# A change to a kernel

A Trainium2 kernel in raw Bass. Each change is traced through the code before it is run; then its result is given, and at the end why.

## The inputs

From the reference program:

~~~python
kernel_name = 'mk_adaln_d1_jaxref_r8_92ca05'
_drawn_inputs = setup_inputs
def setup_inputs(seed: int=0):
    np.random.seed(seed)
    _w = jnp.asarray
    def _L0_attn_setup():
        import jax, jax.numpy as jnp
        import numpy as np
        D_MODEL = 128
        NUM_HEADS = 16
        HEAD_DIM = D_MODEL // NUM_HEADS
        key = jax.random.key(seed)
        ks = jax.random.split(key, 5)
        B, S = (1, 512)
        scale = 0.02
        return {'x': jax.random.normal(ks[0], (B, S, D_MODEL), dtype=jnp.float32), 'w_q': jax.random.normal(ks[1], (D_MODEL, D_MODEL), dtype=jnp.float32) * scale, 'w_k': jax.random.normal(ks[2], (D_MODEL, D_MODEL), dtype=jnp.float32) * scale, 'w_v': jax.random.normal(ks[3], (D_MODEL, D_MODEL), dtype=jnp.float32) * scale, 'w_o': jax.random.normal(ks[4], (D_MODEL, D_MODEL), dtype=jnp.float32) * scale}
    _L0_attn_in = _L0_attn_setup()
    def _L0_ffn_setup():
        import jax, jax.numpy as jnp
        import numpy as np
        SL, BS, HS, FF, E, TOPK = (256, 2, 128, 512, 8, 2)
        key = jax.random.key(seed)
        ks = jax.random.split(key, 6)
        T = SL * BS
        x = jax.random.normal(ks[0], (SL, BS, HS), jnp.float32)
        scores = jax.random.uniform(ks[1], (T, E), jnp.float32)
        expert_weights = jax.random.uniform(ks[2], (T, TOPK), jnp.float32)
        expert_indices = jax.random.randint(ks[3], (T, TOPK), 0, E, jnp.int32)
        w1 = jax.random.normal(ks[4], (E, HS, FF), jnp.float32) * (1.0 / np.sqrt(HS))
        w2 = jax.random.normal(ks[5], (E, FF, HS), jnp.float32) * (1.0 / np.sqrt(FF))
        bias = jnp.zeros((HS,), jnp.float32)
        return dict(x=x, scores=scores, expert_weights=expert_weights, expert_indices=expert_indices, w1=w1, w2=w2, bias=bias)
    _L0_ffn_in = _L0_ffn_setup()
    _L0_c = _w((lambda *s: np.random.randn(*s).astype(np.float32) * 0.05)(2, 128))
    _L0_wmod = _w((lambda *s: np.random.randn(*s).astype(np.float32) * 0.05)(128, 6 * 128) * 128 ** (-0.5))
    _d = {'L0_attn_x': _L0_attn_in['x'], 'L0_attn_w_q': _L0_attn_in['w_q'], 'L0_attn_w_k': _L0_attn_in['w_k'], 'L0_attn_w_v': _L0_attn_in['w_v'], 'L0_attn_w_o': _L0_attn_in['w_o'], 'L0_ffn_scores': _L0_ffn_in['scores'], 'L0_ffn_expert_weights': _L0_ffn_in['expert_weights'], 'L0_ffn_expert_indices': _L0_ffn_in['expert_indices'], 'L0_ffn_w1': _L0_ffn_in['w1'], 'L0_ffn_w2': _L0_ffn_in['w2'], 'L0_ffn_bias': _L0_ffn_in['bias'], 'L0_c': _L0_c, 'L0_wmod': _L0_wmod}
    _x0 = _d['L0_attn_x']
    _d['L0_attn_x'] = jax.random.normal(jax.random.fold_in(jax.random.key(seed), 1), (2, 1024, 128), dtype=_x0.dtype)
    del _x0
    return _d
def setup_inputs(seed=0):
    import zlib
    import numpy as np
    out = dict(_drawn_inputs(seed))
    spreads = {'L0_ffn_bias': (0.0, 0.317)}
    factors = {'L0_attn_w_q': 8.0, 'L0_attn_w_k': 8.0, 'L0_attn_w_v': 8.0, 'L0_attn_w_o': 8.0}
    for name, (base, spread) in spreads.items():
        noise = np.random.default_rng([zlib.crc32(name.encode()), seed]).standard_normal(out[name].shape)
        drawn = base * np.exp(spread * noise) if base else spread * noise
        out[name] = jnp.asarray(drawn.astype(out[name].dtype))
    for name, factor in factors.items():
        out[name] = (out[name] * factor).astype(out[name].dtype)
    return out
~~~

## The kernel

This version passes the check below. Parts that the changes do not touch are left out, as marked.

~~~python
from contextlib import ExitStack
import concourse.bass as bass
from concourse import mybir
F32 = mybir.dt.float32
BF16 = mybir.dt.bfloat16
I32 = mybir.dt.int32
ALU = mybir.AluOpType
ACT = mybir.ActivationFunctionType
AX = mybir.AxisListType
P = 128
EPS = 1e-5
def adaln_block(nc, x, w_q, w_k, w_v, w_o, expert_weights, expert_indices, w1, w2, bias, c, wmod, out):
    B, S, D = x.shape
    H, HD = 16, 8
    assert D == P and H * HD == D
    T = B * S
    NT = T // P
    TB = S // P
    CH = 512
    NCH = T // CH
    CT = CH // P
    E, _, FF = w1.shape
    FT, TOPK = expert_indices.shape
    assert FT == CH
    FB = FF // P
    PARTS = 3
    TERMS = 6
    ROWS = TERMS * HD
    MROWS = 2
    HG = 64
    QH = 4
    G = B * H // QH
    HALVES = S // CH
    U = G * HALVES
    SLOTS = 4
    KT = S // P
    VC = HD + 1
    SCALE = float(HD) ** -0.5
    XB = KT * QH
    MT = QH * CT
    CHAIN = 11
    RSQRT_BITS = 0x5F3759DF
    WARM = 40
    PRING = 4
    ctx = ExitStack()
    with ctx:
        def sb(name, shape, dt=F32):
            return ctx.enter_context(nc.sbuf_tensor(name, shape, dt))
        def sem(name):
            return ctx.enter_context(nc.semaphore(name))
        q_rows = nc.dram_tensor("q_rows", [B * H, ROWS, S], BF16).ap()
        k_rows = nc.dram_tensor("k_rows", [B * H, ROWS, S], BF16).ap()
        gate_rows = nc.dram_tensor("gate_rows", [E, FT], F32).ap()
# ... lines 54 to 69 left out
        gbb_tok = sb("gbb_tok", [P, B, D])
        ident = sb("ident", [P, P])
        ident_b = sb("ident_b", [P, P], BF16)
        ones = sb("ones", [P, P])
        bn = sb("bn", [P, NT, 6])
        mv = sb("mv", [P, NT, 2])
        ve = sb("ve", [P, NT])
        sd = sb("sd", [P, NT])
        rs = sb("rs", [P, 4, NT])
        split = sb("split", [P, NCH, 2, PARTS, CH], BF16)
        resid = sb("resid", [P, 4, CH])
        v_all = sb("v_all", [P, G, KT, QH, VC])
        v_st = sb("v_st", [P, 2, KT, QH, VC])
        q_buf = [sb(f"q_buf{n}", [P, 2, CH], BF16) for n in range(SLOTS)]
        k_buf = [sb(f"k_buf{n}", [P, QH, S], BF16) for n in range(2)]
        negmax = sb("negmax", [P, 2, CT, 2])
        one_rows = sb("one_rows", [MROWS, 2, S], BF16)
        zero_rows = sb("zero_rows", [MROWS, 2, CH], BF16)
        zeros = sb("zeros", [P, CT, 2])
        mparts = sb("mparts", [P, 2, CT, 2, MROWS], BF16)
        mrow_sb = [sb(f"mrow_sb{n}", [2 * MROWS, CH], BF16) for n in range(2)]
        probs = sb("probs", [P, PRING, QH, CH])
        o_sb = sb("o_sb", [P, CH])
        o_rec = sb("o_rec", [P, CT, QH])
        heads = sb("heads", [P, B, HALVES, CT, D])
        heads_t = sb("heads_t", [P, NCH, CH])
        idx_i = sb("idx_i", [P, CT, TOPK], I32)
        idx_f = sb("idx_f", [P, CT, TOPK])
        ew = sb("ew", [P, CT, TOPK])
        hit = sb("hit", [P, E, CT, TOPK])
        gate = sb("gate", [P, CT, E])
        gate_t = sb("gate_t", [E, FT])
        gate_b = sb("gate_b", [P, E, FT])
        h2_t = sb("h2_t", [P, FT])
        w1_sb = [sb(f"w1_sb{n}", [P, FF]) for n in range(2)]
        w2_sb = [sb(f"w2_sb{n}", [P, FB, D]) for n in range(2)]
        act = sb("act", [P, 2, FT])
        acg = sb("acg", [P, 2, FT])
        y_t = sb("y_t", [P, FT])
        credit = sb("credit", [P, 3])
        res = x_sb
        ps = ctx.enter_context(nc.psum_tensor("ps", [P, 8, 512], F32))
        row_scores = [ps[:, 0:2, :], ps[:, 2:4, :]]
        acc = ps[:, 6, :]
        misc = ps[:, 7, :]
        names = ["c_in", "c_turned", "wts_in", "wo_in", "wmod_in", "small_in", "ident_made", "fills_made", "k_filled", "q_cleared", "v_ones", "ones_made", "ident_cleared", "part_low2",
                 "w_turned", "w_turned_sb", "silu", "silu_dve", "mod_mm", "mod_made", "gates_made", "wo_made", "wo_turned",
                 "wo_turned_sb", "stats", "var_ready", "sd_ready", "rstd", "xn_made", "xn_turned", "h_made",
                 "qk_mm", "v_mm", "part_high", "resid_made", "part_mid", "part_low", "v_made", "q_spilled",
                 "k_spilled", "v_staged", "gate_made", "gate_turned", "gate_t_sb", "gate_spilled", "gate_b_in",
                 "gbb_made", "gates_turned", "gbb_tok_made", "x_biased",
                 "row_mm", "max_done", "max_split", "m_turned", "m_copied", "m_rows_a", "m_rows_b",
                 "col_mm", "exp_done", "value_mm", "acc_copied", "o_turned", "o_rec_made", "o_made",
                 "hd_turned", "hd_sb", "proj_mm", "x1_made", "st2", "var2", "sd2", "rstd2", "xn2", "xn2_turned", "h2_made",
                 "w1_in0", "w1_in1", "w2_in0", "w2_in1", "ff1_mm", "gelu_done", "gated", "ff2_mm", "y_sb", "y_turned",
                 "y_added", "stored"]
        s = {n: sem(n) for n in names}
        x_in = [sem(f"x_in{n}") for n in range(NCH)]
        q_in = [sem(f"q_in{n}") for n in range(SLOTS)]
        spilled = [sem(f"spilled{n}") for n in range(8)]
        v_in = [sem(f"v_in{n}") for n in range(2)]
        k_in = [sem(f"k_in{n}") for n in range(2)]
        block = ctx.enter_context(nc.Block())
        x_rows = x.rearrange("b (t p) d -> p (b t) d", p=P)
        out_rows = out.rearrange("b (t p) d -> p (b t) d", p=P)
        q_write = q_rows.rearrange("(b h) (d t) n -> b (h d) t n", b=B, t=TERMS)
        k_write = k_rows.rearrange("(b h) (d t) n -> b (h d) t n", b=B, t=TERMS)
        STEPS = SLOTS * KT
        PROJ = [(0, 1, 4), (0, 0, 5), (1, 1, 0), (1, 0, 6), (2, 1, 5), (3, 1, 4), (2, 0, 5), (3, 0, 4)]
        NP0 = 4
        V_BANK = [7, 4, 6, 6]
        T_BANK = [2, 3, 6, 6]
        PIECES = {-22: ("proj", 4), -21: ("turn", 3), -20: ("proj", 5), -19: ("proj", 6), -16: ("proj", 7),
                  -15: ("value", 2), -14: ("value", 3), -13: ("clear", 0), -4: ("gates", 0), -3: ("gate rows", 0)}
        PREPARE = {-12: 0, -11: 1, -10: 2, -9: 3, -8: 4, -7: 5, -6: 6}
        TAIL = STEPS - LEAD_ROW + 1
        TAIL_PIECES = {TAIL: ("turn", 0), TAIL + 1: ("proj", 0), TAIL + 3: ("turn", 1), TAIL + 4: ("proj", 1),
                       TAIL + 5: ("norm", 0), TAIL + 7: ("turn", 2), TAIL + 8: ("proj", 2)}
        def col_bank(i, q, j):
            return (4, 5, 0, 1)[j] if in_tail(i, q) else 4 + j % 2
        def in_tail(i, q):
            return type(i) is int and i > 0 and q >= TAIL
        def tail_piece(i, q):
            return TAIL_PIECES.get(q, (None, 0)) if in_tail(i, q) else (None, 0)
        def stream(i, q, lead):
            n = q + lead
            unit = i * SLOTS + n // KT
            if n < 0 or (type(unit) is int and unit >= U):
                return None
            return unit, n // KT % SLOTS, n % KT
        def start_of(i, q, lead):
            found = stream(i, q, lead)
            return found if found is not None and found[2] == 0 else None
        def pipeline(eng, step):
            for q in range(-LEAD_ROW, 0):
                step(0, q)
            with eng.Fori(0, U // SLOTS - 1) as i:
                for q in range(STEPS):
                    step(i, q)
            for q in range(STEPS):
                step(U // SLOTS - 1, q)
        def spill(eng, n, ready):
            chunk, is_k, _ = PROJ[n]
            b, at = chunk // HALVES, (chunk % HALVES) * CH
            for at_term, k, part in ((0, 3, 0), (3, 2, 1), (5, 1, 2)) if is_k else ((5, 1, 0), (3, 2, 1), (0, 3, 2)):
                if ready[part]:
                    eng.wait_ge(*ready[part])
                if is_k:
                    src = split[:, chunk, 1, part:part + 1, :].to_broadcast([P, k, CH])
                else:
                    src = split[:, chunk, 0, 0:k, :]
                eng.dma_start((k_write if is_k else q_write)[b][:, at_term:at_term + k, at:at + CH], src).then_inc(spilled[n], 16)
        def load_q(eng, buf, g, half, first=False):
            for par in range(2):
                src = q_rows.rearrange("(g r two) w n -> g two w r n", r=2, two=2)[g, par][:, :, half * CH:(half + 1) * CH]
                eng.dma_start(q_buf[buf][HG * par:HG * par + ROWS, :, :], src).then_inc(q_in[buf], 16)
                if not first:
                    eng.dma_start(q_buf[buf][HG * par + ROWS:HG * par + ROWS + MROWS, :, :], zero_rows[:, :, :]).then_inc(q_in[buf], 16)
        def load_k(eng, buf, g):
            for par in range(2):
                src = k_rows.rearrange("(g r two) w n -> g two w r n", r=2, two=2)[g, par]
                eng.dma_start(k_buf[buf][HG * par:HG * par + ROWS, par::2, :], src).then_inc(k_in[buf], 16)
        def stage_values(eng, buf, g):
            eng.dma_start(v_st[:, buf, :, :, :], v_all[:, g, :, :, :]).then_inc(v_in[buf], 16)
        def send_max_rows(eng, v_next, buf, pair):
            eng.wait_ge(s["m_copied"], 2 * v_next - 1 + pair)
            for par in range(2):
                eng.dma_start(q_buf[buf][HG * par + ROWS:HG * par + ROWS + MROWS, pair, :],
                              mrow_sb[pair][MROWS * par:MROWS * par + MROWS, :]).then_inc(
                                  s["m_rows_b" if pair else "m_rows_a"], 16)
        @block.sync
        def _(sp):
# ... lines 202 to 234 left out
            def step(i, q):
                if type(i) is int and i > 0 and q == TAIL:
                    sp.wait_ge(s["gate_spilled"], 16)
                    sp.dma_start(gate_b[:, :, :], gate_rows.rearrange("(o e) t -> o e t", o=1).to_broadcast([P, E, FT])).then_inc(s["gate_b_in"], 16)
                    for n in range(2):
                        sp.dma_start(w1_sb[n][:, :], w1_v[:, n, :]).then_inc(s[f"w1_in{n}"], 16)
                        sp.dma_start(w2_sb[n][:, :, :], w2_v[:, n, :, :]).then_inc(s[f"w2_in{n}"], 16)
                if start_of(i, q, LEAD_MA):
                    u, t, _ = stream(i, q, LEAD_MA)
                    send_max_rows(sp, u + 1, t, 0)
                if start_of(i, q, LEAD_MB):
                    u, t, _ = stream(i, q, LEAD_MB)
                    send_max_rows(sp, u + 1, t, 1)
                if type(i) is int and q == -12:
                    for n in range(4, 8):
                        spill(sp, n, [(s["part_low2"], n - 3), None, None])
# ... lines 251 to 255 left out
                load = start_of(i, q, LEAD_LOAD)
                if load and not (type(load[0]) is int and load[0] < SLOTS):
                    u, t, _ = load
                    g = i * 2 + (q + LEAD_LOAD) // KT // 2
                    sp.wait_ge(s["col_mm"], (u - 3) * XB)
                    load_q(sp, t, g, t % 2)
                    if t % 2 == 0:
                        sp.wait_ge(s["col_mm"], (u - 2) * XB)
                        load_k(sp, t // 2, g)
                load = start_of(i, q, LEAD_LOAD_V)
                if load and load[1] % 2 == 0 and not (type(load[0]) is int and load[0] < SLOTS):
                    u, t, _ = load
                    sp.wait_ge(s["value_mm"], PRING + KT * (u - 2))
                    stage_values(sp, t // 2, i * 2 + (q + LEAD_LOAD_V) // KT // 2)
            pipeline(sp, step)
            for n in range(1, NCH):
# ... lines 272 to 283 left out
        def _(pool):
# ... lines 285 to 300 left out
            def low2(n):
                chunk, is_k, _ = PROJ[n]
                pool.wait_ge(s["part_mid"], n + 1)
                pool.tensor_tensor(split[:, chunk, is_k, 2, :], resid[:, n % 4, :], split[:, chunk, is_k, 1, :],
                                   ALU.subtract).then_inc(s["part_low2"], 1)
            def split_max(v_next, pair):
                pool.wait_ge(s["max_done"], 2 + MT * (v_next - 1) + (pair + 1) * MT // 2)
                pool.tensor_tensor(mparts[:, pair, :, :, 0], negmax[:, pair, :, :], zeros[:, :, :],
                                   ALU.add).then_inc(s["max_split"], 1)
                pool.wait_ge(s["max_split"], 4 * v_next - 3 + 2 * pair)
                pool.tensor_tensor(mparts[:, pair, :, :, 1], negmax[:, pair, :, :], mparts[:, pair, :, :, 0],
                                   ALU.subtract).then_inc(s["max_split"], 1)
            def step(i, q):
                if start_of(i, q, LEAD_MA):
                    split_max(stream(i, q, LEAD_MA)[0] + 1, 0)
                if start_of(i, q, LEAD_MB):
                    split_max(stream(i, q, LEAD_MB)[0] + 1, 1)
                piece, n = PIECES.get(q, (None, 0))
                if piece == "proj":
                    low2(n)
                if q == -1:
                    pool.wait_ge(s["gbb_tok_made"], 1)
                    pool.wait_ge(s["xn_made"], NT)
                    for n in range(CT, NT):
                        pool.tensor_tensor(x_sb[:, n, :], x_sb[:, n, :], gbb_tok[:, n // TB, :], ALU.add).then_inc(s["x_biased"], 1)
            pipeline(pool, step)
        @block.scalar
        def _(ac):
            ac.dma_start(c_sb[:, :], c).then_inc(s["c_in"], 16)
            for n, w in enumerate((w_q, w_k, w_v)):
                ac.dma_start(w_nat[:, n, :], w).then_inc(s["wts_in"], 16)
            ac.wait_ge(s["c_turned"], 1)
            ac.activation(c_t[:, 0, :], ps[:, 0, 384:384 + B], ACT.Exp, scale=-1.0).then_inc(s["silu"], 1)
            ac.wait_ge(s["w_turned"], 1)
            ac.activation(w_t[:, :, :], ps[:, 7, 0:384].rearrange("p (n d) -> p n d", n=3), ACT.Copy).then_inc(s["w_turned_sb"], 1)
            def modulate(n):
                b = n // HALVES
                ac.wait_ge(s["xn_turned"], n + 1)
                ac.activation(h_t[:, n * CH:(n + 1) * CH], ps[:, T_BANK[n], :], ACT.Identity,
                              bias=mod[:, 0, b:b + 1], scale=mod[:, 1, b:b + 1]).then_inc(s["h_made"], 1)
            def high(n):
                chunk, is_k, bank = PROJ[n]
                ac.wait_ge(s["qk_mm"], n + 1)
                ac.activation(split[:, chunk, is_k, 0, :], ps[:, bank, :], ACT.Copy).then_inc(s["part_high"], 1)
            def mid(n):
                chunk, is_k, _ = PROJ[n]
                ac.wait_ge(s["resid_made"], n + 1)
                ac.activation(split[:, chunk, is_k, 1, :], resid[:, n % 4, :], ACT.Copy).then_inc(s["part_mid"], 1)
            def values(n):
                ac.wait_ge(s["v_ones"], 1)
                ac.wait_ge(s["v_mm"], n + 1)
                for t in range(CT):
                    tile = n * CT + t
                    ac.activation(v_all[:, (tile // TB) * (G // B):(tile // TB + 1) * (G // B), tile % TB, :, 0:HD],
                                  ps[:, V_BANK[n], t * P:(t + 1) * P].rearrange("p (q j d) -> p q j d", q=G // B, j=QH),
                                  ACT.Copy).then_inc(s["v_made"], 1)
            ac.wait_ge(s["mod_made"], 2)
            modulate(0)
            modulate(1)
            high(0)
            for n in range(NP0):
                if n + 1 < NP0:
                    high(n + 1)
                mid(n)
            values(0)
            values(1)
            modulate(2)
            def copy_max(pair, v_next):
                ac.wait_ge(s["m_turned"], 2 * v_next - 1 + pair)
                ac.activation(mrow_sb[pair][:, :], misc_b[0:2 * MROWS, :], ACT.Copy).then_inc(s["m_copied"], 1)
            def copy_acc(u_next):
                ac.wait_ge(s["value_mm"], PRING + KT * u_next)
                ac.activation(o_sb[:, :], acc, ACT.Copy).then_inc(s["acc_copied"], 1)
            def copy_heads(n):
                ac.wait_ge(s["hd_turned"], n + 1)
                ac.activation(heads_t[:, n, :], ps[:, 2, :], ACT.Copy).then_inc(s["hd_sb"], 1)
            misc_b = misc.bitcast(BF16)[:, 0:CH]
            def step(i, q):
                now = stream(i, q, LEAD_COL)
                for j in range(QH):
                    if now:
                        u, _, kt = now
                        if j == 0:
                            ac.wait_ge(s["value_mm"], KT * u + kt + 1)
                        ac.wait_ge(s["col_mm"], XB * u + kt * QH + j + 1)
                        ac.activation(probs[:, kt % PRING, j, :], ps[:, col_bank(i, q, j), :], ACT.Exp,
                                      scale=SCALE).then_inc(s["exp_done"], 1)
                    if j == 2 and start_of(i, q, LEAD_ACC):
                        copy_acc(stream(i, q, LEAD_ACC)[0] + 1)
                if start_of(i, q, LEAD_MA):
                    copy_max(0, stream(i, q, LEAD_MA)[0] + 1)
                if start_of(i, q, LEAD_MB):
                    copy_max(1, stream(i, q, LEAD_MB)[0] + 1)
                piece, n = PIECES.get(q, (None, 0))
                if piece == "turn":
                    modulate(n)
                if piece == "proj":
                    high(n)
                    mid(n)
                if piece == "value":
                    values(n)
                if piece == "clear":
                    ac.wait_ge(s["resid_made"], 8)
                    ac.activation(credit[:, 1:2], ident[:, 0:1], ACT.Copy).then_inc(s["exp_done"], 2)
                if piece == "gates":
                    ac.wait_ge(s["gates_turned"], 1)
                    ac.activation(gbb_tok[:, :, :], misc[:, 0:B * D].rearrange("p (b d) -> p b d", b=B), ACT.Copy).then_inc(s["gbb_tok_made"], 1)
                    ac.activation(wo_t[:, :, :], misc[:, B * D:2 * B * D].rearrange("p (b d) -> p b d", b=B), ACT.Copy).then_inc(s["wo_turned_sb"], 1)
                piece, n = tail_piece(i, q)
                if piece == "turn":
                    copy_heads(n)
                if piece == "norm":
                    ac.wait_ge(s["xn2_turned"], 1)
                    ac.activation(h2_t[:, :], ps[:, 2, :], ACT.Identity, bias=mod[:, 3, 0:1], scale=mod[:, 4, 0:1]).then_inc(s["h2_made"], 1)
            pipeline(ac, step)
            def gelu(i, n):
                g = i * 2 * FB + n
                ac.wait_ge(s["ff1_mm"], g + 1)
                ac.wait_ge(s["gated"], g + 1)
                ac.activation(act[:, n % 2, :], ps[:, n % 2, :], ACT.Gelu).then_inc(s["gelu_done"], 1)
            gelu(0, 0)
            copy_heads(NCH - 1)
            for n in range(1, 2 * FB):
                gelu(0, n)
            with ac.Fori(1, E // 2) as i:
                for n in range(2 * FB):
                    gelu(i, n)
            ac.wait_ge(s["ff2_mm"], E * FB)
            ac.activation(y_t[:, :], ps[:, 2, :], ACT.Identity, bias=gbb[:, 0:1], scale=mod[:, 5, 0:1]).then_inc(s["y_sb"], 1)
        @block.vector
        def _(ve_):
            v = ve_
            def rstd_chain(a, b, var_sem, count, done, base, between=None):
                v.wait_ge(var_sem, count)
                y, half_bits = rs[:, 3, a:b], rs[:, 2, a:b].bitcast(I32)
                v.tensor_scalar(half_bits, ve[:, a:b].bitcast(I32), 1, None, ALU.logical_shift_right).then_inc(done, 1)
                v.wait_ge(done, base + 1)
                v.tensor_scalar(y.bitcast(I32), half_bits, -1, RSQRT_BITS, ALU.mult, ALU.add).then_inc(done, 1)
                for n in range(3):
                    if between:
                        between(n)
                    v.wait_ge(done, base + 2 + 3 * n)
                    v.tensor_tensor(rs[:, 0, a:b], y, ve[:, a:b], ALU.mult).then_inc(done, 1)
                    v.wait_ge(done, base + 3 + 3 * n)
                    v.scalar_tensor_tensor(out=rs[:, 1, a:b], in0=rs[:, 0, a:b], scalar=-0.5, in1=y,
# ... lines 446 to 450 left out
            def statistics(b):
                for t in range(TB):
                    n = b * TB + t
                    if t % CT == 0:
                        v.wait_ge(x_in[n // CT], 16)
                    v.bn_stats(bn[:, n, :], x_sb[:, n, :]).then_inc(s["stats"], 1)
                for t in range(TB):
                    n = b * TB + t
                    v.wait_ge(s["stats"], 2 * TB * b + t + 1)
                    v.bn_aggr(mv[:, n, :], bn[:, n, :]).then_inc(s["stats"], 1)
                v.wait_ge(s["stats"], 2 * TB * (b + 1))
                v.tensor_scalar(ve[:, b * TB:(b + 1) * TB], mv[:, b * TB:(b + 1) * TB, 1], EPS, None, ALU.add).then_inc(s["var_ready"], 1)
            def deviation(b, between=None):
                rstd_chain(b * TB, (b + 1) * TB, s["var_ready"], b + 1, s["rstd"], CHAIN * b, between)
            def normalised(n):
                for t in range(n * CT, (n + 1) * CT):
                    v.tensor_scalar(xn[:, t, :], x_sb[:, t, :], mv[:, t, 0:1], rs[:, 3, t:t + 1],
                                    ALU.subtract, ALU.mult).then_inc(s["xn_made"], 1)
            def residual(n):
                chunk, is_k, bank = PROJ[n]
                v.wait_ge(s["part_high"], n + 1)
                if n > NP0:
                    v.wait_ge(s["part_low2"], n - NP0)
                v.tensor_tensor(resid[:, n % 4, :], ps[:, bank, :], split[:, chunk, is_k, 0, :],
                                ALU.subtract).then_inc(s["resid_made"], 1)
            statistics(0)
            def silu(n):
                if n == 0:
                    v.wait_ge(s["silu"], 1)
                    v.tensor_scalar(c_t[:, 1, :], c_t[:, 0, :], 1.0, None, ALU.add).then_inc(s["silu_dve"], 1)
                    return
                v.wait_ge(s["silu_dve"], n)
                if n == 1:
                    v.reciprocal(c_t[:, 2, :], c_t[:, 1, :]).then_inc(s["silu_dve"], 1)
                else:
                    v.tensor_tensor(c_t[:, 3, :], ps[:, 0, 384:384 + B], c_t[:, 2, :], ALU.mult).then_inc(s["silu_dve"], 1)
            deviation(0, silu)
            normalised(0)
            def modulation(n, a, b, one):
                v.wait_ge(s["mod_mm"], n + 1)
                v.tensor_copy(mod[:, a:b, :], ps[:, 1, a * B:b * B].rearrange("p (n b) -> p n b", b=B)).then_inc(s["mod_made"], 1)
                v.wait_ge(s["mod_made"], 2 * n + 1)
                v.tensor_scalar(mod[:, one, :], mod[:, one, :], 1.0, None, ALU.add).then_inc(s["mod_made"], 1)
# ... lines 494 to 496 left out
            def low(n):
                chunk, is_k, _ = PROJ[n]
                v.wait_ge(s["part_mid"], n + 1)
                v.tensor_tensor(split[:, chunk, is_k, 2, :], resid[:, n % 4, :], split[:, chunk, is_k, 1, :],
                                ALU.subtract).then_inc(s["part_low"], 1)
# ... lines 502 to 540 left out
                    for e in range((n - 4) * E // 2, (n - 3) * E // 2):
                        v.scalar_tensor_tensor(out=hit[:, e, :, :], in0=idx_f[:, :, :], scalar=float(e), in1=ew[:, :, :],
                                               op0=ALU.is_equal, op1=ALU.mult).then_inc(s["gate_made"], 1)
                if n == 6:
                    v.wait_ge(s["gate_made"], 1 + E)
                    v.tensor_reduce(gate[:, :, :].rearrange("p t e -> p e t"), hit[:, :, :, :], AX.X, ALU.add).then_inc(s["gate_made"], 1)
            def row_max(v_next, m):
                v.wait_ge(s["row_mm"], MT * (v_next - 1) + m + 1)
                j, t = m // CT, m % CT
                v.tensor_reduce(negmax[:, j // 2, t, j % 2:j % 2 + 1], row_scores[m % 2].rearrange("p a k -> p (a k)"),
                                AX.X, ALU.max, negate=True).then_inc(s["max_done"], 1)
            def normalise(u_next, b, quad, half):
                o = misc.rearrange("p (t j w) -> p t j w", t=CT, j=QH)
                v.wait_ge(s["o_turned"], u_next)
                v.reciprocal(o_rec[:, :, :], o[:, :, :, HD]).then_inc(s["o_rec_made"], 1)
                v.wait_ge(s["o_rec_made"], u_next)
                v.tensor_tensor(heads[:, b, half, :, bass.ds(quad * QH * HD, QH * HD)].rearrange("p t (j d) -> p t j d", j=QH), o[:, :, :, 0:HD],
                                o_rec[:, :, :].rearrange("p t (j o) -> p t j o", o=1).to_broadcast([P, CT, QH, HD]),
                                ALU.mult).then_inc(s["o_made"], 1)
            def add_projection(n):
                v.wait_ge(s["proj_mm"], n + 1)
                if n == 1:
                    v.wait_ge(s["x_biased"], NT - CT)
                for t in range(CT):
                    v.tensor_tensor(res[:, n * CT + t, :], ps[:, 3, t * P:(t + 1) * P], x_sb[:, n * CT + t, :],
                                    ALU.add).then_inc(s["x1_made"], 1)
            def second_norm():
                for t in range(CT):
                    v.wait_ge(s["x1_made"], t + 1)
                    v.bn_stats(bn[:, t, :], res[:, t, :]).then_inc(s["st2"], 1)
                for t in range(CT):
                    v.wait_ge(s["st2"], t + 1)
                    v.bn_aggr(mv[:, t, :], bn[:, t, :]).then_inc(s["st2"], 1)
                v.wait_ge(s["st2"], 2 * CT)
                v.tensor_scalar(ve[:, 0:CT], mv[:, 0:CT, 1], EPS, None, ALU.add).then_inc(s["var2"], 1)
                rstd_chain(0, CT, s["var2"], 1, s["rstd2"], 0)
                for t in range(CT):
                    v.tensor_scalar(xn[:, t, :], res[:, t, :], mv[:, t, 0:1], rs[:, 3, t:t + 1],
                                    ALU.subtract, ALU.mult).then_inc(s["xn2"], 1)
            def step(i, q):
                now = stream(i, q, LEAD_ROW)
                piece, n = PIECES.get(q - 1, (None, 0))
                if piece == "proj":
                    residual(n)
                if piece == "gate rows":
                    v.wait_ge(s["gate_turned"], 1)
                    v.tensor_copy(gate_t[:, :], misc[0:E, :]).then_inc(s["gate_t_sb"], 1)
                if q in PREPARE:
                    prepare(PREPARE[q])
                if piece == "clear":
                    v.wait_ge(s["v_made"], NT)
                    v.memset(acc, 0.0).then_inc(s["value_mm"], PRING)
                if now:
                    for m in range(2 * now[2], 2 * now[2] + 2):
                        row_max(now[0] + 1, m)
                if start_of(i, q, 0):
                    u, t, _ = stream(i, q, 0)
                    normalise(u + 1, i // 2, i % 2 * 2 + t // 2, t % 2)
                piece, n = tail_piece(i, q)
                if piece == "proj":
                    add_projection(n)
                if piece == "proj" and n == 0:
                    second_norm()
                if piece == "proj" and n == NCH - 2:
                    v.wait_ge(s["gate_b_in"], 16)
                    v.tensor_copy(credit[:, 2:3], ones[:, 0:1]).then_inc(s["gated"], 2)
            pipeline(v, step)
            add_projection(NCH - 1)
            def gates(i):
                for n in range(2 * FB):
                    g = i * 2 * FB + n
                    v.wait_ge(s["gelu_done"], g + 1)
                    v.tensor_tensor(acg[:, n % 2, :], act[:, n % 2, :], gate_b[:, i * 2 + n // FB, :], ALU.mult).then_inc(s["gated"], 1)
            with v.Fori(0, E // 2) as i:
                gates(i)
            v.wait_ge(s["y_turned"], 1)
            for t in range(CT):
                v.tensor_tensor(res[:, t, :], ps[:, 3, t * P:(t + 1) * P], res[:, t, :], ALU.add).then_inc(s["y_added"], 1)
        @block.tensor
        def _(pe):
            pe.wait_ge(s["ident_made"], 2)
            for n in range(WARM):
                pe.matmul(ps[:, 6, 0:P], ident_b[:, :], ident_b[:, :], start=True, stop=True)
            pe.wait_ge(s["c_in"], 16)
            pe.transpose(ps[:, 0, 384:384 + B], c_sb[:, :], ident[0:B, 0:B]).then_inc(s["c_turned"], 1)
            pe.wait_ge(s["wts_in"], 48)
            for n in range(3):
                mm = pe.transpose(ps[:, 7, n * P:(n + 1) * P], w_nat[:, n, :], ident[:, :])
            mm.then_inc(s["w_turned"], 1)
            pe.wait_ge(s["silu_dve"], 3)
            pe.wait_ge(s["wmod_in"], 16)
            def modulation(a, b):
                for n in range(a, b):
                    mm = pe.matmul(ps[:, 1, n * B:(n + 1) * B], wmod_sb[:, n * D:(n + 1) * D], c_t[:, 3, :], start=True, stop=True)
                mm.then_inc(s["mod_mm"], 1)
            def turn_xn(n):
                for t in range(CT):
                    pe.wait_ge(s["xn_made"], n * CT + t + 1)
                    mm = pe.transpose(ps[:, T_BANK[n], t * P:(t + 1) * P], xn[:, n * CT + t, :], ident[:, :])
                mm.then_inc(s["xn_turned"], 1)
            def project(n):
                chunk, is_k, bank = PROJ[n]
                pe.wait_ge(s["h_made"], chunk + 1)
                pe.matmul(ps[:, bank, :], w_t[:, is_k, :], h_t[:, chunk * CH:(chunk + 1) * CH],
                          start=True, stop=True).then_inc(s["qk_mm"], 1)
            def project_v(n):
                for t in range(CT):
                    mm = pe.matmul(ps[:, V_BANK[n], t * P:(t + 1) * P], h_t[:, (n * CT + t) * P:(n * CT + t + 1) * P], w_t[:, 2, :],
                                   start=True, stop=True)
                mm.then_inc(s["v_mm"], 1)
            modulation(0, 2)
            turn_xn(0)
            turn_xn(1)
            pe.wait_ge(s["w_turned_sb"], 1)
            for n in range(NP0):
                project(n)
            pe.wait_ge(s["mod_made"], 1)
            modulation(2, 6)
            project_v(0)
            pe.wait_ge(s["resid_made"], 1)
            project_v(1)
            pe.wait_ge(s["resid_made"], 4)
            turn_xn(2)
            misc_b = misc.bitcast(BF16)[:, 0:CH]
            def row_tile(i, q, m):
                u, buf, _ = stream(i, q, LEAD_ROW)
                j, t = m // CT, m % CT
                if m == 0:
                    loads = i + (q + LEAD_ROW) // STEPS + 1
                    pe.wait_ge(q_in[buf], 64 * loads - 32)
                    if q == -LEAD_ROW:
                        pe.wait_ge(s["k_filled"], 64)
                    if buf % 2 == 0:
                        pe.wait_ge(k_in[buf // 2], 32 * loads)
                pe.wait_ge(s["max_done"], MT * u + m + 1)
                for a in range(S // 512):
                    mm = pe.matmul(row_scores[m % 2][:, a, :], q_buf[buf][:, j // 2, t * P:(t + 1) * P],
                                   k_buf[buf // 2][:, j, a * 512:(a + 1) * 512], start=True, stop=True)
                mm.then_inc(s["row_mm"], 1)
            def col_tile(i, q, j):
                u, buf, kt = stream(i, q, LEAD_COL)
                if kt == 0 and j == 0:
                    pe.wait_ge(s["m_rows_a"], 32 * (u + 1))
                if kt == 0 and j == 2:
                    pe.wait_ge(s["m_rows_b"], 32 * (u + 1))
                if in_tail(i, q) and j == 2:
                    pe.wait_ge(s["max_done"], 2 + MT * U)
                pe.wait_ge(s["exp_done"], XB * u + kt * QH + j + (-1 if in_tail(i, q - 1) else 1))
                pe.matmul(ps[:, col_bank(i, q, j), :], k_buf[buf // 2][:, j, kt * P:(kt + 1) * P], q_buf[buf][:, j // 2, :],
                          start=True, stop=True).then_inc(s["col_mm"], 1)
            def turn_max(v_next, pair):
                pe.wait_ge(s["max_split"], 4 * v_next - 2 + 2 * pair)
                for t in range(CT):
                    mm = pe.transpose(misc_b[0:2 * MROWS, t * P:(t + 1) * P],
                                      mparts[:, pair, t, :, :].rearrange("p j w -> p (j w)"), ident_b[:, :])
                mm.then_inc(s["m_turned"], 1)
            def turn_out(u_next):
                pe.wait_ge(s["acc_copied"], u_next)
                for t in range(CT):
                    mm = pe.transpose(misc[:, t * P:(t + 1) * P], o_sb[:, t * P:(t + 1) * P], ident[:, :])
                mm.then_inc(s["o_turned"], 1)
            def value_tile(i, q):
                u, t, kt = stream(i, q, LEAD_VALUE)
                pe.wait_ge(s["exp_done"], 2 + XB * u + QH * (kt + 1))
                if kt == 0:
                    if t % 2 == 0:
                        pe.wait_ge(v_in[t // 2], 16 * (i + (q + LEAD_VALUE) // STEPS + 1))
                    if type(u) is not int or u > 0:
                        pe.wait_ge(s["acc_copied"], u)
                for j in range(QH):
                    mm = pe.matmul(acc[32 * j:32 * j + VC, :], v_st[:, t // 2, kt, j, :], probs[:, kt % PRING, j, :],
                                   start=(kt == 0), stop=(kt == KT - 1))
                mm.then_inc(s["value_mm"], 1)
            def turn_heads(n):
                b, half = n // HALVES, n % HALVES
                if n > 0:
                    pe.wait_ge(s["hd_sb"], n)
                if n == 2:
                    pe.wait_ge(s["h2_made"], 1)
                for t in range(CT):
                    mm = pe.transpose(ps[:, 2, t * P:(t + 1) * P], heads[:, b, half, t, :], ident[:, :])
                mm.then_inc(s["hd_turned"], 1)
            def project_heads(n):
                pe.wait_ge(s["hd_sb"], n + 1)
                if n > 0:
                    pe.wait_ge(s["x1_made"], n * CT)
                for t in range(CT):
                    mm = pe.matmul(ps[:, 3, t * P:(t + 1) * P], heads_t[:, n, t * P:(t + 1) * P], wo_t[:, n // HALVES, :],
                                   start=True, stop=True)
                mm.then_inc(s["proj_mm"], 1)
            def step(i, q):
                col, row, value = stream(i, q, LEAD_COL), stream(i, q, LEAD_ROW), stream(i, q, LEAD_VALUE)
                if col:
                    col_tile(i, q, 0)
                    col_tile(i, q, 1)
                if value:
                    value_tile(i, q)
                if col:
                    col_tile(i, q, 2)
                    col_tile(i, q, 3)
                if row:
                    row_tile(i, q, 2 * row[2])
                if start_of(i, q, 0):
                    u = stream(i, q, 0)[0]
                    pe.wait_ge(s["m_copied"], 2 * u + 5 if type(u) is not int else min(2 * u + 5, 2 * U))
                    if type(u) is int and u > U - 2:
                        pe.wait_ge(s["o_made"], u)
                    turn_out(u + 1)
                if row:
                    row_tile(i, q, 2 * row[2] + 1)
                if q == -1:
                    pe.wait_ge(s["gate_t_sb"], 1)
                if start_of(i, q, LEAD_MA):
                    u = stream(i, q, LEAD_MA)[0]
                    if type(u) is not int or u > 0:
                        pe.wait_ge(s["m_copied"], 2 * u)
                    turn_max(u + 1, 0)
                if start_of(i, q, LEAD_MB):
                    u = stream(i, q, LEAD_MB)[0]
                    pe.wait_ge(s["m_copied"], 2 * u + 1)
                    if type(u) is not int or u > 1:
                        pe.wait_ge(s["o_made"], u - 1)
                    turn_max(u + 1, 1)
                piece, n = PIECES.get(q, (None, 0))
                if piece == "turn":
                    turn_xn(n)
                if piece == "proj":
                    if n == 5:
                        pe.wait_ge(s["v_made"], 2 * CT)
                    elif n > 5:
                        pe.wait_ge(s["resid_made"], n - 1)
                    project(n)
                if piece == "value":
                    pe.wait_ge(s["v_made"], n * CT)
                    project_v(n)
                if piece == "gates":
                    pe.wait_ge(s["m_copied"], 3)
                    pe.wait_ge(s["gbb_made"], 1 + B)
                    for b in range(B):
                        pe.matmul(misc[:, b * D:(b + 1) * D], gbb_w[:, b, :], ident[:, :], start=True, stop=True)
                    pe.wait_ge(s["wo_made"], B)
                    for b in range(B):
                        mm = pe.transpose(misc[:, (B + b) * D:(B + b + 1) * D], wo_g[:, b, :], ident[:, :])
                    mm.then_inc(s["gates_turned"], 1)
                if piece == "gate rows":
                    pe.wait_ge(s["wo_turned_sb"], 1)
                    pe.wait_ge(s["gate_made"], 2 + E)
                    for t in range(CT):
                        mm = pe.transpose(misc[0:E, t * P:(t + 1) * P], gate[:, t, :], ident[:, :])
                    mm.then_inc(s["gate_turned"], 1)
                piece, n = tail_piece(i, q)
                if piece == "turn":
                    pe.wait_ge(s["max_done"], 2 + MT * U)
                    pe.wait_ge(s["o_made"], min(U, (U // 2) * (n // HALVES + 1)) - (1 if n == NCH - 2 else 0))
                    turn_heads(n)
                if piece == "proj":
                    project_heads(n)
                if piece == "norm":
                    pe.wait_ge(s["hd_sb"], 2)
                    for t in range(CT):
                        pe.wait_ge(s["xn2"], t + 1)
                        mm = pe.transpose(ps[:, 2, t * P:(t + 1) * P], xn[:, t, :], ident[:, :])
                    mm.then_inc(s["xn2_turned"], 1)
                if PIECES.get(q - 1, (None, 0))[0] == "clear":
                    pe.wait_ge(s["value_mm"], PRING)
            pipeline(pe, step)
            def ff1(i, n, count):
                if n % FB == 0:
                    pe.wait_ge(s[f"w1_in{n // FB}"], 16 * (i + 1))
                pe.matmul(ps[:, n % 2, :], w1_sb[n // FB][:, (n % FB) * P:(n % FB + 1) * P], h2_t[:, :],
                          start=True, stop=True).then_inc(s["ff1_mm"], 1)
            def ff2(i, n, start, stop):
                if n % FB == 0:
                    pe.wait_ge(s[f"w2_in{n // FB}"], 16 * (i + 1))
                pe.wait_ge(s["gated"], i * 2 * FB + n + 3)
                pe.matmul(ps[:, 2, :], w2_sb[n // FB][:, n % FB, :], acg[:, n % 2, :], start=start, stop=stop,
                          skip_group_check=True).then_inc(s["ff2_mm"], 1)
            def experts(i, first, last):
                for n in range(2 * FB):
                    if not (last and n == 2 * FB - 1):
                        if n + 1 < 2 * FB:
                            ff1(i, n + 1, None)
                        else:
                            ff1(i + 1, 0, None)
                    ff2(i, n, first and n == 0, last and n == 2 * FB - 1)
            pe.wait_ge(s["exp_done"], 2 + XB * U)
            ff1(0, 0, None)
            pe.wait_ge(s["o_made"], U)
            turn_heads(NCH - 1)
            project_heads(NCH - 1)
# ... lines 831 to 839 left out
LEAD_ACC = 2
LEAD_VALUE = 9
LEAD_COL = LEAD_VALUE + 2
LEAD_MB = LEAD_COL + 3
LEAD_MA = LEAD_MB + 3
LEAD_ROW = LEAD_MB + 8
LEAD_LOAD_V = 24
LEAD_LOAD = 27
_INS = ["L0_attn_x", "L0_attn_w_q", "L0_attn_w_k", "L0_attn_w_v", "L0_attn_w_o", "L0_ffn_expert_weights",
        "L0_ffn_expert_indices", "L0_ffn_w1", "L0_ffn_w2", "L0_ffn_bias", "L0_c", "L0_wmod"]
def kernel(**inputs):
# ... lines 851 to 856 left out
    for name in _INS:
        a = _np.ascontiguousarray(inputs[name])
        arrays[f"in_{name}_dram"] = a
        args.append(nc.dram_tensor(f"in_{name}_dram", a.shape, _mybir.dt.from_np(a.dtype), kind="ExternalInput").ap())
    out = nc.dram_tensor("out_dram", inputs["L0_attn_x"].shape, _mybir.dt.float32, kind="ExternalOutput").ap()
# ... lines 862 to 865 left out
~~~

## The check

Each version is built for the chip and then run in the instruction-level simulator with its race detector on. The run must end, and the outputs must be finite and agree with the reference within bounds. A version can fail by a data race, a semaphore race, a deadlock, NaN or inf, wrong values, a read of memory that it has not written, or a refusal by the build. The simulator fills memory that was never written with NaN and refuses most reads of bytes that still belong to an earlier tile. The race detector takes semaphore waits and drains, with what follows from them, as order. Queue order serves between TensorE's matmuls and transposes, except in the row-tile case below; on another engine it does not order a compute instruction's write after an earlier compute instruction's read, whatever the distance. It also counts as data races, when nothing orders them, two engines on one PSUM bank and 32-partition quadrant, reads included; two matmuls from different row tiles of one tiling mode into one bank and quadrant; and two Pool instructions in which different Q7 cores both read or both write the same 16 partitions, the cores being counted from each operand's start partition. A wait on an engine's compute instruction covers its earlier compute instructions. Most reads of SBUF or PSUM bytes last written under another tensor's name are refused, padding included.

## Change 1, to the kernel above

~~~diff
--- before.py
+++ after.py
@@ -119,7 +119,7 @@
                  "k_spilled", "v_staged", "gate_made", "gate_turned", "gate_t_sb", "gate_spilled", "gate_b_in",
                  "gbb_made", "gates_turned", "gbb_tok_made", "x_biased",
                  "row_mm", "max_done", "max_split", "m_turned", "m_copied", "m_rows_a", "m_rows_b",
-                 "col_mm", "exp_done", "value_mm", "acc_copied", "o_turned", "o_rec_made", "o_made",
+                 "col_mm", "exp_done", "value_mm", "acc_copied", "acc_copied_v", "o_turned", "o_rec_made", "o_made",
                  "hd_turned", "hd_sb", "proj_mm", "x1_made", "st2", "var2", "sd2", "rstd2", "xn2", "xn2_turned", "h2_made",
                  "w1_in0", "w1_in1", "w2_in0", "w2_in1", "ff1_mm", "gelu_done", "gated", "ff2_mm", "y_sb", "y_turned",
                  "y_added", "stored"]
@@ -370,7 +370,8 @@
                 ac.activation(mrow_sb[pair][:, :], misc_b[0:2 * MROWS, :], ACT.Copy).then_inc(s["m_copied"], 1)
             def copy_acc(u_next):
                 ac.wait_ge(s["value_mm"], PRING + KT * u_next)
-                ac.activation(o_sb[:, :], acc, ACT.Copy).then_inc(s["acc_copied"], 1)
+                ac.wait_ge(s["acc_copied_v"], u_next)
+                ac.activation(o_sb[:, 0:CH // 2], acc[:, 0:CH // 2], ACT.Copy).then_inc(s["acc_copied"], 1)
             def copy_heads(n):
                 ac.wait_ge(s["hd_turned"], n + 1)
                 ac.activation(heads_t[:, n, :], ps[:, 2, :], ACT.Copy).then_inc(s["hd_sb"], 1)
@@ -385,12 +386,12 @@
                         ac.wait_ge(s["col_mm"], XB * u + kt * QH + j + 1)
                         ac.activation(probs[:, kt % PRING, j, :], ps[:, col_bank(i, q, j), :], ACT.Exp,
                                       scale=SCALE).then_inc(s["exp_done"], 1)
-                    if j == 2 and start_of(i, q, LEAD_ACC):
+                    if j == 1 and start_of(i, q - 1, LEAD_MA):
+                        copy_max(0, stream(i, q - 1, LEAD_MA)[0] + 1)
+                    if j == 1 and start_of(i, q - 1, LEAD_MB):
+                        copy_max(1, stream(i, q - 1, LEAD_MB)[0] + 1)
+                    if j == 3 and start_of(i, q, LEAD_ACC):
                         copy_acc(stream(i, q, LEAD_ACC)[0] + 1)
-                if start_of(i, q, LEAD_MA):
-                    copy_max(0, stream(i, q, LEAD_MA)[0] + 1)
-                if start_of(i, q, LEAD_MB):
-                    copy_max(1, stream(i, q, LEAD_MB)[0] + 1)
                 piece, n = PIECES.get(q, (None, 0))
                 if piece == "turn":
                     modulate(n)
@@ -590,6 +591,10 @@
                 if piece == "clear":
                     v.wait_ge(s["v_made"], NT)
                     v.memset(acc, 0.0).then_inc(s["value_mm"], PRING)
+                if start_of(i, q, LEAD_ACC):
+                    u = stream(i, q, LEAD_ACC)[0]
+                    v.wait_ge(s["value_mm"], PRING + KT * (u + 1))
+                    v.tensor_copy(o_sb[:, CH // 2:CH], acc[:, CH // 2:CH]).then_inc(s["acc_copied_v"], 1)
                 if now:
                     for m in range(2 * now[2], 2 * now[2] + 2):
                         row_max(now[0] + 1, m)
@@ -740,14 +745,14 @@
                     col_tile(i, q, 3)
                 if row:
                     row_tile(i, q, 2 * row[2])
+                if row:
+                    row_tile(i, q, 2 * row[2] + 1)
                 if start_of(i, q, 0):
                     u = stream(i, q, 0)[0]
                     pe.wait_ge(s["m_copied"], 2 * u + 5 if type(u) is not int else min(2 * u + 5, 2 * U))
                     if type(u) is int and u > U - 2:
                         pe.wait_ge(s["o_made"], u)
                     turn_out(u + 1)
-                if row:
-                    row_tile(i, q, 2 * row[2] + 1)
                 if q == -1:
                     pe.wait_ge(s["gate_t_sb"], 1)
                 if start_of(i, q, LEAD_MA):
~~~

### Trace

1. Hunks. (a) New semaphore `acc_copied_v`. (b) ScalarE `copy_acc` waits `acc_copied_v >= u_next` and copies columns 0:256 of `acc` (bank 6) to `o_sb`. (c) ScalarE step: `copy_max` (bank 7, `mrow_sb`, `m_turned`, `m_copied`) moves to j == 1 of the next step; `copy_acc` moves from j == 2 to j == 3. (d) VectorE copies `acc[:, 256:512]` to `o_sb`, waiting on `value_mm`, incrementing `acc_copied_v`. (e) TensorE: the second `row_tile` moves ahead of the `m_copied` wait and `turn_out`.

2. Numbers. KT = 8, SLOTS = 4, STEPS = 32, U = 16, XB = 32, MT = 16; leads ACC 2, VALUE 9, COL 11, MB 14, MA 17, ROW 22; TAIL = 11. With Q = 32i + q, unit u has: row tiles at Q = 8u−22..8u−15, MA at 8u−17, MB at 8u−14, columns 8u−11..8u−4, values 8u−9..8u−2, acc copy 8u−2, `turn_out` 8u. `copy_max` now runs at 8u−16 (pair 0) and 8u−13 (pair 1). Parts of kernel, prepare, rstd_chain and the SP step are left out and are not guessed at.

3. Does `q - 1` lose or repeat a `copy_max`? MA: n = q+16, a start at q = −16 (u = 0), −8 (u = 1), then q = 0, 8, 16, 24 give u = 4i+2..4i+5. At q = 0, n = 16 names unit 4i+2, the one TensorE turned at q = 31 of the trip before (n = 48, unit 4(i−1)+6). In the last trip u = 14, 15, then None. MB: n = q+13, q = −13, −5, 3, 11, 19, 27. The j loop runs even when `now` is None. All 16 units get both copies, alternating pair 0, pair 1, so `m_copied` counts as before.

4. Bank 6, two readers. The Trainium skill, PSUM page, states that ScalarE and VectorE reads on one bank and quadrant collide even at disjoint columns. ScalarE's copy of unit u waits `acc_copied_v >= u+1`, so it follows VectorE's. VectorE's copy of u+1 waits `value_mm >= 4 + 8(u+2)`, and `value_tile` at kt == 0 waited `acc_copied >= u+1`. The readers alternate strictly. The same `acc_copied` wait puts the next unit's `start=True` matmul after both copies. For u = 0: value 12 = memset 4 + 8 tiles; u = 15: 132, at q = 22 of the last trip.

5. Operands and written bytes. fp32 PSUM read, fp32 SBUF write on VectorE: legal. All 128 partitions of `acc` were written by `v.memset(acc, 0.0)`, earlier on VectorE and covered by the `value_mm` count. `turn_out` waits `acc_copied >= u_next`, which follows both halves.

6. Does VectorE overwrite `o_sb` while `turn_out(u)` (unit u−1, TensorE at Q = 8u−8) reads it? The copy at 8u−2 waits for the value tile of step 8u−2, later on TensorE; a wait covers earlier instructions. Ordered by the `value_mm` wait.

7. Deadlock at Q = 8u−2? VectorE's copy needs TensorE's value tile of this step, which needs `exp_done` of column step Q−2 and col tiles j = 0, 1, needing exps of step Q−1. No earlier TensorE wait needs a `row_max` of step Q: the row tiles of Q−1 wait `max_done >= MT*u+m+1`, the reduce of m−2 (two credits), done at Q−2. ScalarE's `copy_acc` then waits on VectorE, which has steps before Q ahead of it and, for u = 0, the "gate rows" copy of step −2, whose `gate_turned` TensorE signals at q = −3. No cycle.

8. Deadlock from the later `copy_max`? Pair 0: TensorE `turn_max` ends step 8u−17; ScalarE copies at 8u−16 after exps j = 0, 1, which need col tiles and, through `value_mm`, the value tile of two steps before (for u = 1, the memset's credit). TensorE waits: `m_copied >= 2u'+5` at 8u', u' = u−2, the same step 8u−16, value 2u+1 = this copy; it sits after the col and row tiles, and ScalarE needs nothing beyond them. MB wait `2u+1` at 8u−14 and MA wait `2u` at 8u−17 (copy made at 8u−21) are met. SP `send_max_rows` waits for the copy; TensorE needs `m_rows_a/b` at 8u−11. The SP printed order holds loads at 8u−19 (mod 8: 8u−11) behind it, waiting `col_mm` of finished units. "gates" at q = −4 waits `m_copied >= 3`, made at q = −8. All waits can be met.

9. Bank 7 sequence around unit u: `turn_max` pair 0 (8u−17), copy, `turn_out` unit u−2 (8u−16, after `m_copied`), `normalise`, `turn_max` pair 1 (8u−14, after `o_made >= u−1`), copy (8u−13), `turn_max` pair 0 of u+1 (8u−9, after `m_copied >= 2u+2`). Each handover has its wait. The copy of pair 0 against the previous `normalise` read is ordered through `o_made` before pair 1. In the tail, `turn_out` for u > 14 waits `o_made`; for u = 14, `m_copied >= 32` covers a pair 1 turn that waited `o_made >= 14`.

10. Prologue on bank 7: u = 1 pair 1 is turned at q = −6, now copied at q = −5. TensorE "gates" at q = −4 writes `misc[:, 0:256]` and on, after `pe.wait_ge(s["m_copied"], 3)`. Count 3 is u = 1 pair 0; the pair 1 copy is count 4. Is the read of count 4 ordered before the write by another route? In the passing code the copy stood at the end of ScalarE step −6; TensorE step −5 col tile j = 2 waits for exp j = 0 of step −5, which covered it. Now the copy sits after exp j = 1 of step −5. Waits at TensorE step −4 (u = 0, kt = 7): j = 0 waits `exp_done >= 29`; with credit 2 that is exp number 27, kt = 6, j = 2, in step −5, after the copy on ScalarE. The wait covers it, and col tiles precede "gates". Closed by that `exp_done` wait.

11. `mrow_sb[pair]` rewrite against SP's DMA read of the previous unit. Pair 0 of u+1 is copied at 8u−8 after `m_turned`; TensorE passed `m_rows_a >= 32(u+1)` at 8u−11 before the turn at 8u−9. Pair 1 likewise through `m_rows_b`, turn at 8u−6. `mparts` rewrite by Pool follows `max_done` of later row tiles, which follow the turn on TensorE; both tiles of a step still precede that step's `turn_max`.

12. Early copies: pair 0 of u = 0 at q = −16 now follows ScalarE's `high(6)`/`mid(6)` and precedes `high(7)`; pair 1 at q = −13 follows `values(3)`. TensorE at q = −14 waits `m_copied >= 1`: met at −16, needing the turn at −17 only. The turn at −17 versus `values(0)` on bank 7: `v_made >= 8` at q = −20.

13. Hunk (e). The second row tile waits `max_done` of the previous step's odd reduce and writes banks 2:4; moving it earlier removes no wait. `normalise` still follows both `row_max`. ScalarE neighbours: `copy_acc` after exp j = 3 delays `acc_copied`, needed at 8u−1 by kt == 0 and at 8u.

14. Weighing. No certain fault appears. The riskiest new access is VectorE's read of bank 6, closed by `ac.wait_ge(s["acc_copied_v"], u_next)` and `pe.wait_ge(s["acc_copied"], u)`; next the late `copy_max` before "gates", closed by the `exp_done` wait. Values are unchanged, so the version should pass.

Verdict before the run: it passes the check (chance of passing: 85 in 100).

### Result

The version passed the check.

## Why change 1 passed

A near version failed with a data race:

~~~text
PsumBankConflict: PSUM bank conflict (core 0): Activation READ(ps) and the earlier DVE READ(ps) both use PSUM bank 6, partitions 0-31, and nothing orders them: the earlier instruction is DVE instruction #154 and engine Activation is only synchronized with DVE instructions through #150.
Prior Instruction I-1992 : DVE TensorCopy wait:S[value_mm]>=12 out=[dt.float32@o_sb_set+256:[[512, 128], [1, 256]]] in=[dt.float32@ps_set+3328:[[4096, 128], [1, 256]]]  update:S[acc_copied_v]++1
[cut]
~~~

From that version to this one:

~~~diff
--- before.py
+++ after.py
@@ -371,4 +371,5 @@
             def copy_acc(u_next):
                 ac.wait_ge(s["value_mm"], PRING + KT * u_next)
+                ac.wait_ge(s["acc_copied_v"], u_next)
                 ac.activation(o_sb[:, 0:CH // 2], acc[:, 0:CH // 2], ACT.Copy).then_inc(s["acc_copied"], 1)
             def copy_heads(n):
@@ -701,5 +702,4 @@
             def turn_out(u_next):
                 pe.wait_ge(s["acc_copied"], u_next)
-                pe.wait_ge(s["acc_copied_v"], u_next)
                 for t in range(CT):
                     mm = pe.transpose(misc[:, t * P:(t + 1) * P], o_sb[:, t * P:(t + 1) * P], ident[:, :])
@@ -713,5 +713,4 @@
                     if type(u) is not int or u > 0:
                         pe.wait_ge(s["acc_copied"], u)
-                        pe.wait_ge(s["acc_copied_v"], u)
                 for j in range(QH):
                     mm = pe.matmul(acc[32 * j:32 * j + VC, :], v_st[:, t // 2, kt, j, :], probs[:, kt % PRING, j, :],
~~~

The change splits the evacuation of `acc` (`ps[:, 6, :]`) between VectorE (columns 256:512) and ScalarE (columns 0:256). Both reads cover all 128 partitions of bank 6. The Trainium skill, "PSUM — Partial Sum Buffer", states that a ScalarE read and a VectorE read of one bank and quadrant collide even at disjoint columns; the check's rule and the message agree with it.

The line that keeps it right is `ac.wait_ge(s["acc_copied_v"], u_next)` in `copy_acc`. The near version lacks it. There both engines waited only on `value_mm`, and for unit 0 both are released at 4 + 8 = 12. The message names I-1992, the VectorE copy with `value_mm>=12`, writing `o_sb` at +256 and reading `ps` at 3328 = 6·512 + 256. The ScalarE side is cut; it is likely the activation in `copy_acc`. Waits on `acc_copied_v` on TensorE order TensorE after each reader, not the readers against each other.

With the ScalarE wait, `acc_copied` follows both halves, so `pe.wait_ge(s["acc_copied"], u)` in `value_tile` and the wait in `turn_out` cover the VectorE copy too. The next VectorE copy waits for value tiles that come after that wait. The pass is a simulator result; the chip was not run.

The trace in hindsight. Step 4 decided it: it named the two readers of bank 6 and the `acc_copied_v` wait, which the near version's message confirms.

Step 7 holds in "done at Q−2": with the two credits, the row tiles of step Q−1 wait for the reduces of m−2, made at Q−2. Step 8 is imprecise in "loads at 8u−19": that load, of unit u+1, stands before the send at 8u−17 in SP's order; the one behind it is at 8u−11, of unit u+2. Its "waiting `col_mm` of finished units" holds: the load of unit u at 8u−27 waits at most for `(u - 2) * XB`, the columns up to unit u−3, which end at 8u−28.

Step 8's SP order rested partly on left-out lines; the pass settles it for the simulator.

To carry over. When the evacuation of one PSUM bank is split by columns between ScalarE and VectorE, check for a wait that orders one reader after the other on every trip; waits by TensorE on both copies do not order them. Once chained, the later reader's semaphore covers both for TensorE.
